# A change to a kernel

A Trainium2 kernel in raw Bass. Each change is traced through the code before it is run; then its result is given, and at the end why.

## The inputs

The reference program's inputs, by name, type and shape:

~~~text
L0_attn_hidden_states: float32 [2, 512, 256]
L0_attn_Wq: float32 [256, 2048]
L0_attn_Wk: float32 [256, 2048]
L0_attn_Wv: float32 [256, 2048]
L0_attn_Wo: float32 [2048, 256]
L0_attn_bo: float32 [256]
L0_ffn_router_w: float32 [256, 8]
L0_ffn_gate_w: float32 [8, 256, 256]
L0_ffn_up_w: float32 [8, 256, 256]
L0_ffn_down_w: float32 [8, 256, 256]
L0_ffn_shared_gate_w: float32 [256, 256]
L0_ffn_shared_up_w: float32 [256, 256]
L0_ffn_shared_down_w: float32 [256, 256]
L1_attn_Wqkv: float32 [256, 384]
L1_attn_bqkv: float32 [384]
L1_attn_Wo: float32 [256, 256]
L1_attn_bo: float32 [256]
L1_ffn_router_w: float32 [256, 8]
L1_ffn_gate_w: float32 [8, 256, 256]
L1_ffn_up_w: float32 [8, 256, 256]
L1_ffn_down_w: float32 [8, 256, 256]
L1_ffn_shared_gate_w: float32 [256, 256]
L1_ffn_shared_up_w: float32 [256, 256]
L1_ffn_shared_down_w: float32 [256, 256]
~~~

## The kernel

This version passes the check below. Parts that the changes do not touch are left out, as marked.

~~~python
from contextlib import ExitStack
import concourse.bass as bass
from concourse import mybir
F32 = mybir.dt.float32
F32R = mybir.dt.float32r
BF16 = mybir.dt.bfloat16
I32 = mybir.dt.int32
U32 = mybir.dt.uint32
ALU = mybir.AluOpType
ACT = mybir.ActivationFunctionType
AX = mybir.AxisListType
P = 128
B, S, D = 2, 512, 256
NT = B * S // P
TB = S // P
KC = D // P
EPS = 1e-5
INNER = 2048
SL = 512
NS = INNER // SL
CH = SL // P
HC = 64
E, F = 8, 256
FC = F // P
NR = NT + E - 1
NSF = 4
NU = NT + NR
def routed(u):
    return u - NSF if NSF <= u < NSF + NR else None
def shared_tile(u):
    return u if u < NSF else u - NR
NQ, NKV, HD = 32, 8, 8
GH = NQ // NKV
QKV = HD * (NQ + 2 * NKV)
KEND = HD * (NQ + NKV)
HW = 64
MAXAT = 6 * HD
VW = 32
NG = B * NKV
SCALE = float(1.0 / HD ** 0.5)
def build(nc, a, out, phases=4):
    ctx = ExitStack()
    with ctx:
        def sem(name):
            return ctx.enter_context(nc.semaphore(name))
        arena_at = [0]
        names = {}
        def at(name, shape, dt, where):
            n = 1
            for d in shape[1:]:
                n *= d
            size = n * (2 if dt == BF16 else 4)
            t = nc.alloc_sbuf_tensor_at(name, shape, dt, offset=where[0])
            where[0] += (size + 31) // 32 * 32
            assert where[0] <= LIMIT, (name, where[0], LIMIT, here[0])
            return t
        base = nc.sbuf_base
        LIMIT = nc.sbuf_usable_end
        fence = ctx.enter_context(nc.sbuf_tensor("arena", [P, (LIMIT - base - 256) // 4], F32))
# ... lines 60 to 64 left out
        xT = at("xT", [P, KC, B * S], F32, here)
        in_y, l1_in_y = [here[0]], [here[0]]
        y = at("y", [P, NT, D], F32, here)
        ident = at("ident", [P, P], F32, here)
# ... lines 69 to 152 left out
        qkv = at("qkv", [P, NT, QKV], F32, l1)
        part = [[at(f"part{b}_{i}", [P, TB, KEND], BF16, l1) for i in range(3)] for b in range(B)]
        oT = at("oT", [P, S], F32, l1)
        kT = [at(f"kT{b}", [P, NKV, 2, S], BF16, l1) for b in range(B)]
        assert l1[0] >= me[0]
        qs = [at(f"qs{b}", [P, TB, NQ, HW], BF16, l1) for b in range(B)]
        ks1 = at("ks1", [P, TB, NKV, 2, P], BF16, l1)
        vals = at("vals", [P, NT, NKV, VW], F32, l1)
        bqkv = at("bqkv", [P, QKV], F32, l1)
        wqkv = at("wqkv", [P, KC, QKV], F32, l1)
# ... lines 163 to 167 left out
        rest, ks = [rest0, rest1], [ks0, ks1]
        qT1 = [at(f"qT1_{i}", [P, 2, S], BF16, l1_in_y) for i in range(2)]
        qT2 = [at(f"qT2_{i}", [P, 2, S], BF16, l1_in_y) for i in range(2)]
        att = xn
        psum = ctx.enter_context(nc.psum_tensor("psum", [P, 8 * 512], F32))
        ps = [psum[:, i * 512:(i + 1) * 512] for i in range(8)]
        sorted_x = [nc.dram_tensor(f"sorted_x{l}", [NR * P, D], F32).ap() for l in range(2)]
        sorted_y = [nc.dram_tensor(f"sorted_y{l}", [NR * P, D], F32).ap() for l in range(2)]
# ... lines 176 to 182 left out
        xn_ready, xT_made, xT_ready = sem("xn_ready"), sem("xT_made"), sem("xT_ready")
# ... lines 184 to 198 left out
        def trio(name):
            return [sem(f"{name}{l}") for l in range(2)]
# ... lines 201 to 212 left out
        qkv_made, qkv_ready, turn_copied = (sem(n) for n in ("qkv_made", "qkv_ready", "turn_copied"))
        q_stacked, k_stacked = trio("q_stacked"), trio("k_stacked")
        ks0_consts, l1_consts, l1_loaded, part_ready = sem("ks0_consts"), sem("l1_consts"), sem("l1_loaded"), sem("part_ready")
# ... lines 216 to 221 left out
        def split_mm(o, lhs, rhs, start, stop, **kw):
            nc.tensor.matmul(o, lhs[0], rhs[0], start=start, stop=False, **kw)
            nc.tensor.matmul(o, lhs[0], rhs[1], start=False, stop=False, **kw)
            return nc.tensor.matmul(o, lhs[1], rhs[0], start=False, stop=stop, **kw)
        ORDER = [("K", b, t) for b in range(B) for t in range(TB)]
# ... lines 227 to 232 left out
        NP_ = len(ORDER)
        BY_ACT = [n for n in ORDER if n[0] in ("K", "G", "Q", "KVO")]
        BY_DVE = [n for n in ORDER if n[0] in ("K", "S", "KV", "N", "KVO", "BC")]
        BANKS = 4
        def made(s, n):
            return s * NP_ + ORDER.index(n) + 1
        def act_through(s, n):
            return s * len(BY_ACT) + BY_ACT.index(n) + 1
        def dve_through(s, n):
            return s * len(BY_DVE) + BY_DVE.index(n) + 1
        def bank(n):
            return ps[ORDER.index(n) % BANKS]
        acc = [[ps[4 + 2 * b + i] for i in range(2)] for b in range(B)]
        NORMS = 8
        def load(eng, dst, src, s):
            return eng.dma_start(dst, src).then_inc(s, 16)
        def sync_program(sp):
            xv = a["L0_attn_hidden_states"].rearrange("b (t p) d -> p (b t) d", p=P)
# ... lines 251 to 283 left out
        def small_loads(sp):
            for dst, name in ((bo0, "L0_attn_bo"), (bo1, "L1_attn_bo")):
                load(sp, dst[:], a[name].partition_broadcast(P), small_loaded)
            sp.wait_ge(consts, N_CONSTS)
            for l in range(2):
                load(sp, router[l][:, :, 0:E], a[f"L{l}_ffn_router_w"].rearrange("(c p) n -> p c n", p=P), small_loaded)
            for l in range(2):
                for i in range(NR):
                    load(sp, sorted_x[l][i * P:(i + 1) * P, :], zeros[:], zeroed)
        SMALL = 16 * 4
        def shared_loads(sp, l):
            pre = f"L{l}_ffn_"
            if l:
                sp.wait_ge(gu_made[0], NU)
                sp.wait_ge(d_made[0], NU)
            for i, n in enumerate(("gate", "up")):
                load(sp, shared_gu[:, :, i * F:(i + 1) * F], a[f"{pre}shared_{n}_w"].rearrange("(c p) f -> p c f", p=P),
                     shared_w[l])
            load(sp, shared_d[:], a[f"{pre}shared_down_w"].rearrange("(c p) f -> p c f", p=P), shared_w[l])
# ... lines 303 to 312 left out
            def fetch(r):
                if r >= 4:
                    sp.wait_ge(xgT_made[l], r - 3)
                load(sp, xg[r % 4][:], sorted_x[l][r * P:(r + 1) * P, :], xg_loaded[l][r % 4])
# ... lines 317 to 323 left out
        N_CONSTS = 13
# ... lines 325 to 327 left out
            def link(ins):
                count[0] += 1
                ins.then_inc(pool_chain, 1)
                pool.wait_ge(pool_chain, count[0])
# ... lines 332 to 365 left out
        def pool_rstd(pool, n):
            half = slice((n % 2) * TB, (n % 2 + 1) * TB)
            pool.wait_ge(consts, 3)
            pool.wait_ge(var_ready, 2 * (n + 1))
            nc.gpsimd.tensor_tensor(rstd[:, half], var[:, half], mhalf[:, half], ALU.pow).then_inc(rstd_ready, 1)
            pool.wait_ge(rstd_ready, 2 * n + 1)
            nc.gpsimd.tensor_tensor(shift[n // 2 % 2][:, half], nmean[n // 2 % 2][:, half], rstd[:, half],
                                    ALU.mult).then_inc(rstd_ready, 1)
        def pool_l1(pool):
            g = nc.gpsimd
            g.memset(vals[:], 0.0).then_inc(l1_consts, 1)
            g.memset(ks[1][:].bitcast(F32), 0.0).then_inc(l1_consts, 1)
            for b in range(B):
                g.memset(qs[b][:, :, :, MAXAT:HW].bitcast(F32), 0.0).then_inc(l1_consts, 1)
            pool.wait_ge(l1_consts, 4)
            for ver in range(2):
                at_ = ver * HW + MAXAT
                g.memset(ks[1][:, :, :, ver, at_:at_ + 3], 1.0).then_inc(l1_consts, 1)
            g.memset(vals[:, :, :, HD:HD + 1], 1.0).then_inc(l1_consts, 1)
        def pool_l0(pool, link):
            g = nc.gpsimd
            stage = {"k": (wk_f, wk_hi, wk_lo), "q": (wq_f, wq_hi, wq_lo)}
            def weight_lo(n, s):
                full, hi, lo = stage[n]
                if s:
                    pool.wait_ge(product, made(s - 1, (n.upper(), 1, TB - 1)))
                pool.wait_ge(w_hi_ready[n], s + 1)
                g.tensor_tensor(lo[:], full[:], hi[:].bitcast(F32), ALU.subtract).then_inc(w_lo_ready[n], 1)
            weight_lo("k", 0)
            for half in range(2):
                sl = slice(half * TB, (half + 1) * TB)
                pool.wait_ge(split_hi, half + 1)
                g.tensor_tensor(xn_lo[:, sl], xn[:, sl], xn_hi[:, sl].bitcast(F32), ALU.subtract).then_inc(split_lo, 1)
            weight_lo("q", 0)
            for s in range(NS):
                for b in range(B):
                    pool.wait_ge(dve_done, dve_through(s, ("K", b, TB - 1)))
                    hi, lo = k_hi[b][:].bitcast(F32), k_lo[b][:].bitcast(F32)
                    if s or b:
                        pool.wait_ge(product, made(s, ("S", 0, 0)) if b else made(s - 1, ("S", 1, 0)))
                    link(g.tensor_tensor(ksum_t[:], hi[:, 0:2], hi[:, 2:4], ALU.add))
                    link(g.tensor_tensor(rest_of(lo)[0], lo[:, 0], lo[:, 1], ALU.add))
                    link(g.tensor_tensor(ksum_t[:, 1], ksum_t[:, 0], ksum_t[:, 1], ALU.add))
                    link(g.tensor_tensor(ksum_t[:, 0], lo[:, 2], lo[:, 3], ALU.add))
                    link(g.tensor_tensor(ksum_t[:, 0], ksum_t[:, 0], ksum[:], ALU.add))
                    g.tensor_tensor(ksum[:], ksum_t[:, 0], ksum_t[:, 1], ALU.add).then_inc(ksum_ready, 1)
                if s + 1 < NS:
                    weight_lo("k", s + 1)
                    weight_lo("q", s + 1)
        def rest_of(_):
            return [ksum[:]]
# ... lines 417 to 432 left out
        def vector_program(dve):
            v = nc.vector
            count = [0]
            def link(ins):
                count[0] += 1
                ins.then_inc(dve_chain, 1)
                dve.wait_ge(dve_chain, count[0])
            def mark(ins):
                count[0] += 1
                ins.then_inc(dve_chain, 1)
            def settle():
                dve.wait_ge(dve_chain, count[0])
            dve.wait_ge(consts, 4)
            v.tensor_copy(identb[:], ident[:]).then_inc(const_casts, 1)
            for i in range(2):
                for j in range(2):
                    v.memset(same_head[i * HC:(i + 1) * HC, j * HC:(j + 1) * HC], float(i == j)).then_inc(const_casts, 1)
            def stats(src, half):
                tiles = range(half * TB, (half + 1) * TB)
                for t in tiles:
                    mark(v.bn_stats(stat[:, t, :], src[:, t, :]))
                settle()
                for t in tiles:
                    mark(v.bn_aggr(mv[:, t, :], stat[:, t, :]))
                settle()
                sl = slice(half * TB, (half + 1) * TB)
                v.tensor_scalar(var[:, sl], mv[:, sl, 1], EPS, None, ALU.add).then_inc(var_ready, 1)
                v.tensor_scalar(nmean[src is y][:, sl], mv[:, sl, 0], -1.0, None, ALU.mult).then_inc(var_ready, 1)
            def residual(p, make_y):
                for half in range(2):
# ... lines 463 to 479 left out
            def turn_lo(i):
                dve.wait_ge(xT_ready, i + 1)
                cols = slice(i * 256, (i + 1) * 256)
                v.tensor_tensor(xT_lo[:, :, cols], ps[i][:].rearrange("p (c n) -> p c n", c=KC),
                                xT_hi[:, :, cols].bitcast(F32), ALU.subtract).then_inc(xT_lo_ready, 1)
            for half in range(2):
                dve.wait_ge(x_loaded, 32)
# ... lines 487 to 501 left out
            def l0_y(b):
                dve.wait_ge(out_done, b + 1)
                for t in range(b * TB, (b + 1) * TB):
                    v.tensor_tensor(y[:, t, :], acc[b][t % TB // 2][:, t % 2 * D:(t % 2 + 1) * D], bo0[:],
                                    ALU.add).then_inc(y_ready, 1)
            residual(0, l0_y)
            for p in range(1, phases):
                make_y = dve_l1(dve, link, mark, settle) if p == 2 else dve_moe(dve, link, p // 2)
                residual(p, make_y)
        def dve_slice(dve, link, s):
            v = nc.vector
            def q_low(b, j):
                dve.wait_ge(q_hi_ready, (s * B + b) * CH + j + 1)
                v.tensor_tensor(q_lo[b][:, j], q[b][:, j], q_hi[b][:, j].bitcast(F32), ALU.subtract).then_inc(q_lo_ready, 1)
            for n in ORDER:
                kind, b, i = n
# ... lines 518 to 535 left out
                elif kind == "N":
                    v.tensor_scalar(rec[:], pt[:], 1e-6, None, ALU.max).then_inc(dve_done, 1)
                    dve.wait_ge(dve_done, dve_through(s, n))
                    link(v.reciprocal(rec[:], rec[:]))
                    link(v.tensor_copy(rec_hi[b][:], rec[:]))
                    v.tensor_tensor(rec_lo[b][:], rec[:], rec_hi[b][:].bitcast(F32),
                                    ALU.subtract).then_inc(rec_ready, 1)
                    continue
                elif kind == "KVO":
# ... lines 545 to 554 left out
        def dve_moe(dve, link, l):
# ... lines 556 to 562 left out
            dve.wait_ge(logits_read[l], 1)
            v.tensor_reduce(best[:], lg[:], AX.X, ALU.max).then_inc(best_ready[l], 1)
            dve.wait_ge(best_ready[l], 1)
            link(v.tensor_tensor(hot_f[:], lg[:], best[:].unsqueeze(2).to_broadcast([P, NT, E]), ALU.is_ge))
# ... lines 567 to 594 left out
            for i in range(NU + 2):
# ... lines 596 to 600 left out
                if i >= 2:
# ... lines 602 to 606 left out
                    dst = y_shared[:, shared_tile(u), :] if r is None else yr[r % 4][:]
                    v.tensor_copy(dst, ps[6 + u % 2][:, 0:D]).then_inc(yr_ready[l], 1)
            dve.wait_ge(yr_ready[l], NU)
            def moe_y(half):
                dve.wait_ge(gathered[l][half], 16 * TB)
                for t in range(half * TB, (half + 1) * TB):
                    v.tensor_tensor(y[:, t, :], y[:, t, :], y_shared[:, t, :], ALU.add).then_inc(y_ready, 1)
            return moe_y
        def scalar_program(act):
            def turn(p, i):
                act.wait_ge(xT_made, 4 * p + i + 1)
                cols = slice(i * 256, (i + 1) * 256)
                dst = xT_hi if p == 0 else xT
                nc.scalar.activation(dst[:, :, cols], ps[i][:].rearrange("p (c n) -> p c n", c=KC),
                                     ACT.Copy).then_inc(xT_ready, 1)
            def weight_hi(n, s):
                full, hi = {"k": (wk_f, wk_hi), "q": (wq_f, wq_hi)}[n]
                if s:
                    act.wait_ge(product, made(s - 1, (n.upper(), 1, TB - 1)))
                    act.wait_ge(w_lo_ready[n], s)
                act.wait_ge(w_loaded[n], 16 * (s + 1))
                nc.scalar.activation(hi[:], full[:], ACT.Copy).then_inc(w_hi_ready[n], 1)
            def normalise(p):
                for half in range(2):
                    act.wait_ge(rstd_ready, 2 * (4 * p + half + 1))
                    for t in range(half * TB, (half + 1) * TB):
                        nc.scalar.activation(xn[:, t, :], x[:, t, :], ACT.Identity, bias=shift[0][:, t:t + 1],
                                             scale=rstd[:, t:t + 1]).then_inc(xn_ready, 1)
                    if p:
                        turn(p, 2 * half)
                        turn(p, 2 * half + 1)
            def complete(p):
                for t in range(NT):
                    if p == phases - 1:
                        act.wait_ge(last_summed, t + 1)
                        act.wait_ge(rstd_ready, 2 * (4 * p + 2 + t // TB + 1))
                    nc.scalar.activation(x[:, t, :], x[:, t, :], ACT.Identity,
                                         bias=shift[1][:, t:t + 1]).then_inc(x_summed, 1)
# ... lines 645 to 675 left out
            for p in range(1, phases):
# ... lines 677 to 682 left out
                if p == 1 and phases > 2:
# ... lines 684 to 688 left out
                    for ver in range(2):
                        at_ = ver * HW + MAXAT
                        nc.scalar.activation(ks0[:, :, :, ver, at_:at_ + 3], ones[:, 0:TB * NKV * 3].rearrange(
                            "p (t g i) -> p t g i", t=TB, g=NKV), ACT.Copy).then_inc(ks0_consts, 1)
            complete(phases - 1)
        def act_moe(act, l):
# ... lines 695 to 718 left out
            def turn_x(p):
                if p == 0:
                    pe.wait_ge(consts, 4)
                for i in range(4):
                    for t in (2 * i, 2 * i + 1):
                        pe.wait_ge(xn_ready, NT * p + t + 1)
                        for c in range(KC):
                            last = nc.tensor.transpose(ps[i][:, c * 256 + t % 2 * P:c * 256 + (t % 2 + 1) * P],
                                                       xn[:, t, c * P:(c + 1) * P], ident[:])
                    last.then_inc(xT_made, 1)
# ... lines 729 to 738 left out
        def pe_slice(pe, s):
            mm = nc.tensor.matmul
            def out_mm(b, t, j, passes):
                o = acc[b][t // 2][:, t % 2 * D:(t % 2 + 1) * D]
                tok = slice(t * P, (t + 1) * P)
                return split_mm(o, (q_hi[b][:, j, tok], q_lo[b][:, j, tok]), (kvo_hi[b][:, j], kvo_lo[b][:, j]),
                                start=(s == 0 and j == 0 and t % 2 == 0), stop=(s == NS - 1 and j == CH - 1),
                                skip_group_check=True)
            for pos, n in enumerate(ORDER):
                kind, b, i = n
                prev = pos - BANKS if pos >= BANKS else max(q_ for q_ in range(NP_) if q_ % BANKS == pos)
                ps_ = s if pos >= BANKS else s - 1
                if ps_ >= 0:
                    pn = ORDER[prev]
                    if pn in BY_DVE:
                        pe.wait_ge(dve_done, dve_through(ps_, pn))
                    else:
                        pe.wait_ge(act_done, act_through(ps_, pn))
                pt = bank(n)
                if kind == "K":
                    if (b, i) == (0, 0):
                        pe.wait_ge(w_lo_ready["k"], s + 1)
                    tok = slice((b * TB + i) * P, (b * TB + i + 1) * P)
                    for c in range(KC):
                        last = split_mm(pt[:], (xT_hi[:, c, tok], xT_lo[:, c, tok]), (wk_hi[:, c], wk_lo[:, c]),
                                        c == 0, c == KC - 1)
                elif kind == "Q":
                    if (b, i) == (0, 0):
                        pe.wait_ge(w_lo_ready["q"], s + 1)
                    ch, tok = slice(i * P, (i + 1) * P), slice(b * S, (b + 1) * S)
                    for c in range(KC):
                        last = split_mm(pt[:], (wq_hi[:, c, ch], wq_lo[:, c, ch]), (xT_hi[:, c, tok], xT_lo[:, c, tok]),
                                        c == 0, c == KC - 1)
                elif kind == "G":
                    if s == 0:
                        pe.wait_ge(split_lo, b + 1)
                    ch = slice(i * P, (i + 1) * P)
                    for t in range(TB):
                        pe.wait_ge(dve_done, dve_through(s, ("K", b, t)))
                        last = split_mm(pt[:], (xn_hi[:, b * TB + t, ch], xn_lo[:, b * TB + t, ch]),
                                        (k_hi[b][:, t], k_lo[b][:, t]), t == 0, t == TB - 1)
                elif kind == "S":
                    pe.wait_ge(ksum_ready, s * B + b + 1)
                    for j in range(CH):
                        last = mm(pt[:, j * P:(j + 1) * P], ksum[:, j * P:(j + 1) * P], ones[:], start=True, stop=True)
                elif kind == "KV":
                    pe.wait_ge(w_loaded["v"], 16 * (s + 1))
                    pe.wait_ge(act_done, act_through(s, ("G", b, KC - 1)))
                    for j in range(CH):
                        ch = slice(j * P, (j + 1) * P)
                        for c in range(KC):
                            last = mm(pt[:, ch], wv_f[:, c, ch], kx[:, c, ch], start=(c == 0), stop=(c == KC - 1))
                elif kind == "N":
                    pe.wait_ge(dve_done, dve_through(s, ("S", b, 0)))
                    pe.wait_ge(act_done, act_through(s, ("Q", b, CH - 1)))
                    for j in range(CH):
                        last = mm(pt[j * 32:(j + 1) * 32, :], nk[b][:, j], q[b][:, j], start=True, stop=True)
                elif kind == "KVO":
                    pe.wait_ge(w_loaded["o"], 16 * (s + 1))
                    pe.wait_ge(dve_done, dve_through(s, ("KV", b, 0)))
                    for j in (2 * i, 2 * i + 1):
                        last = mm(pt[:, j % 2 * D:(j % 2 + 1) * D], kv[b][:, j], wo_f[:, j], start=True, stop=True)
                else:
                    if b:
                        if i == 0:
                            pe.wait_ge(q_lo_ready, (s * B) * CH + CH)
                            pe.wait_ge(dve_done, dve_through(s, ("KVO", 0, 1)))
                        for j in range(CH):
                            last = out_mm(0, i, j, 3)
                        if s == NS - 1 and i == TB - 1:
                            last.then_inc(out_done, 1)
                    pe.wait_ge(rec_ready, s * B + b + 1)
                    mm(pt[:], pick_r[:, i], rec_hi[b][:], start=True, stop=False)
                    last = mm(pt[:], pick_r[:, i], rec_lo[b][:], start=False, stop=True)
                last.then_inc(product, 1)
            pe.wait_ge(dve_done, dve_through(s, ("KVO", 1, 1)))
# ... lines 815 to 820 left out
        def pe_moe(pe, l):
            mm = nc.tensor.matmul
            if l == 0:
                pe.wait_ge(small_loaded, SMALL)
            pe.wait_ge(y_ready, (2 * l + 1) * NT)
            for c in range(KC):
                for j in range(4):
                    pe.wait_ge(xT_ready, 4 * (2 * l + 1) + j + 1)
                    last = mm(ps[6][j * 32:(j + 1) * 32, 0:2 * P], router[l][:, c], xT[:, c, j * 2 * P:(j + 1) * 2 * P],
                              start=(c == 0), stop=(c == KC - 1), skip_group_check=True)
            last.then_inc(logits_made[l], 1)
            pe.wait_ge(lgT_ready[l], 1)
            for i in range(2):
                last = nc.tensor.transpose(ps[6][:, (2 + i) * P:(3 + i) * P], lgT[:, i * P:(i + 1) * P], ident[:])
            last.then_inc(logits_made[l], 1)
            def ranks():
                pe.wait_ge(hot_ready[l], 1)
                for t in range(NT):
                    o = ps[7][:, t * E:(t + 1) * E]
                    for j in range(t):
                        mm(o, onesb[:], hot[:, j], start=(j == 0), stop=False)
                    mm(o, below[:], hot[:, t], start=(t == 0), stop=True)
                for j in range(NT):
                    last = mm(ps[7][:, NT * E:(NT + 1) * E], onesb[:], hot[:, j], start=(j == 0), stop=(j == NT - 1))
                last.then_inc(rank_made[l], 1)
            def gate_up(u):
# ... lines 847 to 849 left out
                if r is None:
# ... lines 851 to 853 left out
                    for c in range(KC):
                        last = mm(ps[2 + u % 2][:], xT[:, c, t * P:(t + 1) * P], shared_gu[:, c],
                                  start=(c == 0), stop=(c == KC - 1))
                else:
                    if r == 0:
                        pe.wait_ge(moe_w[l], 16 * 3 * E)
                    pe.wait_ge(xgT_ready[l], r + 1)
                    for c in range(KC):
                        last = mm(ps[2 + u % 2][:], xgT[r % 2][:, c], w_gu[:, bass.ds(experts[r], 1), c, :],
                                  start=(c == 0), stop=(c == KC - 1))
                last.then_inc(gu_made[l], 1)
            def turn_h(u):
                pe.wait_ge(h_ready[l], u + 1)
                if u >= 2:
                    pe.wait_ge(hT_ready[l], u - 1)
                for c in range(FC):
                    last = nc.tensor.transpose(ps[4 + u % 2][:, c * P:(c + 1) * P], h[u % 2][:, c * P:(c + 1) * P], ident[:])
                last.then_inc(hT_made[l], 1)
            def turn_rows(r):
                pe.wait_ge(xg_loaded[l][r % 4], 16 * (r // 4 + 1))
                if r >= 2:
                    pe.wait_ge(xgT_ready[l], r - 1)
                for c in range(KC):
                    last = nc.tensor.transpose(ps[r % 2][:, c * P:(c + 1) * P], xg[r % 4][:, c * P:(c + 1) * P], ident[:])
                last.then_inc(xgT_made[l], 1)
            def down(u):
                r = routed(u)
                pe.wait_ge(hT_ready[l], u + 1)
                if u == 0:
                    pe.wait_ge(logits_read[l], 1)
                elif u == 1:
                    pe.wait_ge(rank_read[l], 1)
                else:
                    pe.wait_ge(yr_ready[l], u - 1)
                for c in range(FC):
                    w = shared_d[:, c] if r is None else w_d[:, bass.ds(experts[r], 1), c, :]
                    last = mm(ps[6 + u % 2][:, 0:D], hT[u % 2][:, c], w, start=(c == 0), stop=(c == FC - 1))
                last.then_inc(d_made[l], 1)
            experts = {}
            for i in range(NU + 2):
                if i == 0:
                    ranks()
                if i < NU:
                    gate_up(i)
                if 1 <= i <= NU:
                    turn_h(i - 1)
                r = i + 2 - NSF
                if 0 <= r < NR:
                    if r == 0:
                        pe.wait_ge(expert_ready[l], 1)
                        for k in range(NR):
                            experts[k] = pe.value_load(expert[0:1, k:k + 1], min_val=0, max_val=E - 1)
                    turn_rows(r)
                if i >= 2:
                    down(i - 2)
        STEPS = NG * TB
        LAG = 7
        K1_AT = (15, 16, 19, 20, 23, 24, 27, 28)
        def turns_at(c):
            items = []
            if c < TB:
                items.append(("k", 0, TB + c))
            if c in K1_AT:
                items.append(("k", 1, K1_AT.index(c)))
            if c % TB == 0 and c // TB + 1 < NG:
                items.append(("q1", 0, c // TB + 1))
            if c % TB == 1 and 0 <= (c - 5) // TB < NG:
                items.append(("q2", 0, (c - 5) // TB))
            if c % TB == 2 and 0 <= (c - 14) // TB < NG:
                items.append(("o", 0, (c - 14) // TB))
            return items
        END = STEPS + 12
        FIRST = [("k", 0, t) for t in range(TB)] + [("q1", 0, 0)]
        TURNS = FIRST + [x_ for c_ in range(END) for x_ in turns_at(c_)]
        BY_READER = {"act": [x_ for x_ in TURNS if x_[0] != "o"], "dve": [x_ for x_ in TURNS if x_[0] == "o"]}
        def turn_no(what):
            return TURNS.index(what) + 1
        def wait_read(eng, what):
            if what[0] == "o":
                eng.wait_ge(att_ready, BY_READER["dve"].index(what) + 1)
            else:
                eng.wait_ge(turn_copied, BY_READER["act"].index(what) + 1)
        def act_l1(act):
            def copy_turn(what):
                kind, b, i = what
                act.wait_ge(turned, turn_no(what))
                bank7 = ps[7].bitcast(BF16)
                if kind == "k":
                    half, t = i // TB, i % TB
                    dst, src = kT[b][:, half * 4:half * 4 + 4, :, t * P:(t + 1) * P], bank7.rearrange(
                        "p (g w n) -> p g w n", g=4, w=2)
                else:
                    dst, src = (qT1 if kind == "q1" else qT2)[i % 2][:], bank7.rearrange("p (i n) -> p i n", i=2)
                nc.scalar.activation(dst, src, ACT.Copy).then_inc(turn_copied, 1)
            for i, (at_, n) in enumerate(((0, 3), (3, 2), (5, 1))):
                act.wait_ge(part_ready, i + 1)
                for t in range(TB):
                    stack_queries(nc.scalar, 0, t, i, at_, n).then_inc(q_stacked[0], 1)
            for what in FIRST:
                copy_turn(what)
            for c in range(END):
                d = c - LAG
                if 0 <= d < STEPS:
                    if d >= 3:
                        act.wait_ge(av_done, d - 2)
                for j in range(GH):
                    if j == 2:
                        for what in turns_at(c):
                            if what[0] != "o":
                                copy_turn(what)
                    if 0 <= d < STEPS:
                        act.wait_ge(s2_made, d * GH + j + 1)
                        nc.scalar.activation(pr[d % 3][:, j], ps[4 + j % 2], ACT.Exp, scale=SCALE).then_inc(exp_ready, 1)
            for t in range(NT):
                act.wait_ge(attT_made, t + 1)
                nc.scalar.activation(xT[:, :, t * P:(t + 1) * P],
                                     ps[t % 4][:, 0:D].rearrange("p (c n) -> p c n", c=KC), ACT.Copy).then_inc(attT_ready, 1)
        def stack_queries(eng, b, t, i, at_, n):
            dst = qs[b][:, t, :, at_ * HD:(at_ + n) * HD].rearrange("p h (n d) -> p h n d", d=HD)
            src = part[b][i][:, t, 0:NQ * HD].rearrange("p (h d) -> p h d", d=HD).unsqueeze(2).to_broadcast([P, NQ, n, HD])
            if eng is nc.scalar:
                return eng.activation(dst, src, ACT.Copy)
            return eng.tensor_copy(dst, src)
        def stack_keys(eng, b, ver, at_, i):
            return eng.tensor_copy(ks[b][:, :, :, ver, ver * HW + at_ * HD:ver * HW + (at_ + 1) * HD],
                                   part[b][i][:, :, NQ * HD:].rearrange("p t (g d) -> p t g d", d=HD))
        KEY_PARTS = (0, 1, 2, 0, 1, 0)
        def pool_l1_loop(pool, link):
            g = nc.gpsimd
            b = 1
            def split(i, t):
                src = qkv[:, b * TB + t, 0:KEND] if i == 0 else rest[b][i - 1][:, t]
                link(g.tensor_copy(part[b][i][:, t], src))
                if i < 2:
                    link(g.tensor_tensor(rest[b][i][:, t], src, part[b][i][:, t], ALU.subtract))
            work = [lambda i=i, t=t: split(i, t) for i in range(3) for t in range(TB)]
            work += [lambda ver=ver, at_=at_, i=i: stack_keys(g, b, ver, at_, i).then_inc(k_stacked[b], 1)
                     for ver in range(2) for at_, i in enumerate(KEY_PARTS)]
            work += [lambda t=t, i=i, at_=at_, n=n: stack_queries(g, b, t, i, at_, n).then_inc(q_stacked[b], 1)
                     for i, (at_, n) in enumerate(((0, 3), (3, 2), (5, 1))) for t in range(TB)]
            pool.wait_ge(qkv_ready, NT)
            for n in range(NG):
                for _ in range(12 if n == 0 else 6):
                    if work:
                        work.pop(0)()
                bb, gg = n // NKV, n % NKV
                pool.wait_ge(max_read, (n + 1) * TB * 2)
                to = [qs[bb][:, :, gg * GH:(gg + 1) * GH, MAXAT + i] for i in range(3)]
                m = mx[n % 2]
                link(g.tensor_copy(to[0], m[:]))
                link(g.tensor_tensor(mr[0][:], m[:], to[0], ALU.subtract))
                link(g.tensor_copy(to[1], mr[0][:]))
                link(g.tensor_tensor(mr[1][:], mr[0][:], to[1], ALU.subtract))
                g.tensor_copy(to[2], mr[1][:]).then_inc(max_ready, 1)
        def pe_l1(pe):
            mm = nc.tensor.matmul
            pe.wait_ge(l1_loaded, 48)
            for t in range(NT):
                pe.wait_ge(xT_ready, 4 * 2 + t // 2 + 1)
                if t >= 3:
                    pe.wait_ge(qkv_ready, t - 2)
                for c in range(KC):
                    last = mm(ps[4 + t % 3][:, 0:QKV], xT[:, c, t * P:(t + 1) * P], wqkv[:, c],
                              start=(c == 0), stop=(c == KC - 1))
                last.then_inc(qkv_made, 1)
            def turn(what):
                n = TURNS.index(what)
                if n:
                    wait_read(pe, TURNS[n - 1])
                kind, b, i = what
                if kind == "o":
                    pe.wait_ge(oT_ready, i + 1)
                    for t in range(TB):
                        last = nc.tensor.transpose(ps[7][:, t * P:(t + 1) * P], oT[:, t * P:(t + 1) * P], ident[:])
                elif kind == "k":
                    pe.wait_ge(k_stacked[b], 2 * len(KEY_PARTS))
                    half, t = i // TB, i % TB
                    for k in range(8):
                        last = nc.tensor.transpose(ps[7].bitcast(BF16)[:, k * P:(k + 1) * P],
                                                   ks[b][:, t, half * 4 + k // 2, k % 2, :], identb[:])
                else:
                    b, g = i // NKV, i % NKV
                    pe.wait_ge(q_stacked[b], 3 * TB)
                    if kind == "q2":
                        pe.wait_ge(max_ready, i + 1)
                    for k in range(2):
                        for t in range(TB):
                            last = nc.tensor.transpose(
                                ps[7].bitcast(BF16)[:, (k * TB + t) * P:(k * TB + t + 1) * P],
                                qs[b][:, t, GH * g + 2 * k:GH * g + 2 * k + 2, :].rearrange("p h w -> p (h w)"), identb[:])
                last.then_inc(turned, 1)
            def scores1(c, i):
                n, t = c // TB, c % TB
                b, g = n // NKV, n % NKV
                if 2 * c + i >= 2:
                    pe.wait_ge(max_read, 2 * c + i - 1)
                if t == 0 and i == 0:
                    wait_read(pe, ("q1", 0, n))
                    if g in (0, NKV // 2):
                        wait_read(pe, ("k", b, TB - 1 if g == 0 else 2 * TB - 1))
                for ver in range(2):
                    last = mm(ps[2 * i + ver], qT1[n % 2][:, i, t * P:(t + 1) * P], kT[b][:, g, ver, :],
                              start=True, stop=True)
                last.then_inc(s1_made, 1)
            def scores2(d, i):
                n, kc = d // TB, d % TB
                b, g = n // NKV, n % NKV
                if kc == 0 and i == 0:
                    wait_read(pe, ("q2", 0, n))
                for ver in range(2):
                    k = d * GH + 2 * i + ver
                    if k >= 2:
                        pe.wait_ge(exp_ready, k - 1)
                    mm(ps[4 + ver], kT[b][:, g, ver, kc * P:(kc + 1) * P], qT2[n % 2][:, i, :], start=True,
                       stop=True).then_inc(s2_made, 1)
            def weigh(d):
                n, kc = d // TB, d % TB
                b, g = n // NKV, n % NKV
                pe.wait_ge(exp_ready, (d + 1) * GH)
                if kc == 0 and n:
                    pe.wait_ge(oT_ready, n)
                for j in range(GH):
                    last = mm(ps[6][j * VW:(j + 1) * VW, :], vals[:, b * TB + kc, g, :], pr[d % 3][:, j],
                              start=(kc == 0), stop=(kc == TB - 1), skip_group_check=True)
                last.then_inc(av_done, 1)
            for what in FIRST:
                turn(what)
            pe.wait_ge(qkv_ready, NT)
            for c in range(END):
                d = c - LAG
                if c < STEPS:
                    scores1(c, 0)
                if 0 <= d < STEPS:
                    scores2(d, 0)
                for what in turns_at(c):
                    turn(what)
                if 0 <= d - 1 < STEPS and (d - 1) % TB:
                    weigh(d - 1)
                if c < STEPS:
                    scores1(c, 1)
                if 0 <= d < STEPS:
                    scores2(d, 1)
                if 0 <= d - 1 < STEPS and (d - 1) % TB == 0:
                    weigh(d - 1)
            for t in range(NT + 1):
                if t < NT:
                    pe.wait_ge(att_ready, NG)
                    if t >= 4:
                        pe.wait_ge(attT_ready, t - 3)
                    for c in range(KC):
                        last = nc.tensor.transpose(ps[t % 4][:, c * P:(c + 1) * P], xn[:, t, c * P:(c + 1) * P], ident[:])
                    last.then_inc(attT_made, 1)
                if t:
                    u = t - 1
                    pe.wait_ge(attT_ready, u + 1)
                    if u >= 4:
                        pe.wait_ge(y_ready, 2 * NT + u - 3)
                    for c in range(KC):
                        last = mm(ps[4 + u % 4][:, 0:D], xT[:, c, u * P:(u + 1) * P], wo1[:, c],
                                  start=(c == 0), stop=(c == KC - 1))
                    last.then_inc(proj_made, 1)
        def dve_l1(dve, link, mark, settle):
            v = nc.vector
            dve.wait_ge(l1_loaded, 48)
            def take(t):
                dve.wait_ge(qkv_made, t + 1)
                v.tensor_tensor(qkv[:, t, :], ps[4 + t % 3][:, 0:QKV], bqkv[:], ALU.add).then_inc(qkv_ready, 1)
            for t in range(TB):
                take(t)
            dve.wait_ge(qkv_ready, TB)
            dve.wait_ge(l1_consts, 7)
            dve.wait_ge(ks0_consts, 3)
            src = qkv[:, 0:TB, 0:KEND]
            for i in range(3):
                v.tensor_copy(part[0][i][:], src).then_inc(part_ready, 1)
                dve.wait_ge(part_ready, i + 1)
                if i < 2:
                    link(v.tensor_tensor(rest[0][i][:], src, part[0][i][:], ALU.subtract))
                    src = rest[0][i][:]
                take(TB + i)
            take(NT - 1)
            for ver in range(2):
                for at_, i in enumerate(KEY_PARTS):
                    stack_keys(v, 0, ver, at_, i).then_inc(k_stacked[0], 1)
            dve.wait_ge(qkv_ready, NT)
            mark(v.tensor_copy(vals[:, :, :, 0:HD], qkv[:, :, KEND:QKV].rearrange("p t (g d) -> p t g d", d=HD)))
            settle()
            def maximum(c, i):
                n, t = c // TB, c % TB
                dve.wait_ge(s1_made, 2 * c + i + 1)
                if t == 0 and n >= 2:
                    dve.wait_ge(max_ready, n - 1)
                v.tensor_reduce(mx[n % 2][:, t, 2 * i:2 * i + 2], psum[:, i * 1024:(i + 1) * 1024].rearrange(
                    "p (h n) -> p h n", h=2), AX.X, ALU.max, negate=True).then_inc(max_read, 1)
            def outputs(n):
                b, g = n // NKV, n % NKV
                dve.wait_ge(turned, turn_no(("o", 0, n)))
                o = ps[7].rearrange("p (t h w) -> p t h w", t=TB, h=GH)
                link(v.reciprocal(dn[:], o[:, :, :, HD]))
                for t in range(TB):
                    ins = v.tensor_tensor(
                        xn[:, b * TB + t, g * GH * HD:(g + 1) * GH * HD].rearrange("p (h d) -> p h d", d=HD),
                        o[:, t, :, 0:HD], dn[:, t, :].unsqueeze(2).to_broadcast([P, GH, HD]), ALU.mult)
                    if t < TB - 1:
                        mark(ins)
                    else:
                        ins.then_inc(att_ready, 1)
            for c in range(END):
                if c % TB == 0 and c >= 12 and (c - 12) // TB < NG:
                    n = (c - 12) // TB
                    dve.wait_ge(av_done, (n + 1) * TB)
                    v.tensor_copy(oT[:], ps[6]).then_inc(oT_ready, 1)
                if c < STEPS:
                    maximum(c, 0)
                if c % TB == 3 and 0 <= (c - 15) // TB < NG:
                    outputs((c - 15) // TB)
                if c < STEPS:
                    maximum(c, 1)
            def l1_y(half):
                for t in range(half * TB, (half + 1) * TB):
                    dve.wait_ge(proj_made, t + 1)
                    v.tensor_tensor(y[:, t, :], ps[4 + t % 4][:, 0:D], bo1[:], ALU.add).then_inc(y_ready, 1)
            return l1_y
        @block.sync
        def _(eng):
            sync_program(eng)
        @block.gpsimd
        def _(eng):
            gpsimd_program(eng)
        @block.vector
        def _(eng):
            vector_program(eng)
        @block.scalar
        def _(eng):
            scalar_program(eng)
        @block.tensor
        def _(eng):
            tensor_program(eng)
_INS = ['L0_attn_hidden_states', 'L0_attn_Wq', 'L0_attn_Wk', 'L0_attn_Wv', 'L0_attn_Wo', 'L0_attn_bo',
        'L0_ffn_router_w', 'L0_ffn_gate_w', 'L0_ffn_up_w', 'L0_ffn_down_w', 'L0_ffn_shared_gate_w',
        'L0_ffn_shared_up_w', 'L0_ffn_shared_down_w', 'L1_attn_Wqkv', 'L1_attn_bqkv', 'L1_attn_Wo', 'L1_attn_bo',
        'L1_ffn_router_w', 'L1_ffn_gate_w', 'L1_ffn_up_w', 'L1_ffn_down_w', 'L1_ffn_shared_gate_w',
        'L1_ffn_shared_up_w', 'L1_ffn_shared_down_w']
def kernel(**inputs):
    import numpy as np
    import concourse.bacc as bacc
    from concourse.bass_utils import run_bass_kernel_spmd
    nc = bacc.Bacc("TRN2", target_bir_lowering=False, num_devices=1)
    arrays, args = {}, {}
    for name in _INS:
        arr = np.ascontiguousarray(inputs[name])
        arrays[f"in_{name}"] = arr
        args[name] = nc.dram_tensor(f"in_{name}", arr.shape, mybir.dt.from_np(arr.dtype), kind="ExternalInput").ap()
    out = nc.dram_tensor("out_x", (B, S, D), F32, kind="ExternalOutput").ap()
    build(nc, args, out)
    r = run_bass_kernel_spmd(nc, [arrays], core_ids=[0])
    return r.results[0]["out_x"]
~~~

## The check

Each version is built for the chip and then run in the instruction-level simulator with its race detector on. The run must end, and the outputs must be finite and agree with the reference within bounds. A version can fail by a data race, a semaphore race, a deadlock, NaN or inf, wrong values, a read of memory that it has not written, or a refusal by the build. The simulator fills memory that was never written with NaN and refuses most reads of bytes that still belong to an earlier tile.

## Change 1, to the kernel above

~~~diff
--- before.py
+++ after.py
@@ -908,7 +908,8 @@
                     down(i - 2)
         STEPS = NG * TB
         LAG = 7
-        K1_AT = (15, 16, 19, 20, 23, 24, 27, 28)
+        QKV_BANK = (4, 5, 6, 0, 1, 2, 3, 4)
+        K1_AT = (19, 20, 23, 24, 35, 36, 39, 40)
         def turns_at(c):
             items = []
             if c < TB:
@@ -928,6 +929,9 @@
         BY_READER = {"act": [x_ for x_ in TURNS if x_[0] != "o"], "dve": [x_ for x_ in TURNS if x_[0] == "o"]}
         def turn_no(what):
             return TURNS.index(what) + 1
+        def turn_bank(n):
+            return ps[(7, 5, 6, 7, 5)[n] if n < len(FIRST) else 7]
+        LAST_IN_BANK = {3: 0, 4: 1, 5: 3}
         def wait_read(eng, what):
             if what[0] == "o":
                 eng.wait_ge(att_ready, BY_READER["dve"].index(what) + 1)
@@ -937,22 +941,27 @@
             def copy_turn(what):
                 kind, b, i = what
                 act.wait_ge(turned, turn_no(what))
-                bank7 = ps[7].bitcast(BF16)
+                turned_ = turn_bank(TURNS.index(what)).bitcast(BF16)
                 if kind == "k":
                     half, t = i // TB, i % TB
-                    dst, src = kT[b][:, half * 4:half * 4 + 4, :, t * P:(t + 1) * P], bank7.rearrange(
+                    dst, src = kT[b][:, half * 4:half * 4 + 4, :, t * P:(t + 1) * P], turned_.rearrange(
                         "p (g w n) -> p g w n", g=4, w=2)
                 else:
-                    dst, src = (qT1 if kind == "q1" else qT2)[i % 2][:], bank7.rearrange("p (i n) -> p i n", i=2)
+                    dst, src = (qT1 if kind == "q1" else qT2)[i % 2][:], turned_.rearrange("p (i n) -> p i n", i=2)
                 nc.scalar.activation(dst, src, ACT.Copy).then_inc(turn_copied, 1)
-            for i, (at_, n) in enumerate(((0, 3), (3, 2), (5, 1))):
-                act.wait_ge(part_ready, i + 1)
+            def query_stack(hh, i):
+                act.wait_ge(part_ready, 3 * hh + i + 1)
                 for t in range(TB):
-                    stack_queries(nc.scalar, 0, t, i, at_, n).then_inc(q_stacked[0], 1)
-            for what in FIRST:
+                    stack_queries(nc.scalar, 0, t, i, HALVES[hh]).then_inc(q_stacked[0], 1)
+            for i in range(3):
+                query_stack(0, i)
+                copy_turn(FIRST[i])
+            for what in FIRST[3:]:
                 copy_turn(what)
             for c in range(END):
                 d = c - LAG
+                if c < 6 and c % 2 == 1:
+                    query_stack(1, c // 2)
                 if 0 <= d < STEPS:
                     if d >= 3:
                         act.wait_ge(av_done, d - 2)
@@ -968,9 +977,14 @@
                 act.wait_ge(attT_made, t + 1)
                 nc.scalar.activation(xT[:, :, t * P:(t + 1) * P],
                                      ps[t % 4][:, 0:D].rearrange("p (c n) -> p c n", c=KC), ACT.Copy).then_inc(attT_ready, 1)
-        def stack_queries(eng, b, t, i, at_, n):
-            dst = qs[b][:, t, :, at_ * HD:(at_ + n) * HD].rearrange("p h (n d) -> p h n d", d=HD)
-            src = part[b][i][:, t, 0:NQ * HD].rearrange("p (h d) -> p h d", d=HD).unsqueeze(2).to_broadcast([P, NQ, n, HD])
+        HALVES = (slice(0, NQ // 2), slice(NQ // 2, NQ))
+        QUERY_AT = ((0, 3), (3, 2), (5, 1))
+        def stack_queries(eng, b, t, i, heads=slice(0, NQ)):
+            at_, n = QUERY_AT[i]
+            nh = heads.stop - heads.start
+            dst = qs[b][:, t, heads, at_ * HD:(at_ + n) * HD].rearrange("p h (n d) -> p h n d", d=HD)
+            src = part[b][i][:, t, heads.start * HD:heads.stop * HD].rearrange(
+                "p (h d) -> p h d", d=HD).unsqueeze(2).to_broadcast([P, nh, n, HD])
             if eng is nc.scalar:
                 return eng.activation(dst, src, ACT.Copy)
             return eng.tensor_copy(dst, src)
@@ -989,11 +1003,11 @@
             work = [lambda i=i, t=t: split(i, t) for i in range(3) for t in range(TB)]
             work += [lambda ver=ver, at_=at_, i=i: stack_keys(g, b, ver, at_, i).then_inc(k_stacked[b], 1)
                      for ver in range(2) for at_, i in enumerate(KEY_PARTS)]
-            work += [lambda t=t, i=i, at_=at_, n=n: stack_queries(g, b, t, i, at_, n).then_inc(q_stacked[b], 1)
-                     for i, (at_, n) in enumerate(((0, 3), (3, 2), (5, 1))) for t in range(TB)]
+            work += [lambda t=t, i=i: stack_queries(g, b, t, i).then_inc(q_stacked[b], 1)
+                     for i in range(3) for t in range(TB)]
             pool.wait_ge(qkv_ready, NT)
             for n in range(NG):
-                for _ in range(12 if n == 0 else 6):
+                for _ in range(6):
                     if work:
                         work.pop(0)()
                 bb, gg = n // NKV, n % NKV
@@ -1009,37 +1023,38 @@
             mm = nc.tensor.matmul
             pe.wait_ge(l1_loaded, 48)
             for t in range(NT):
-                pe.wait_ge(xT_ready, 4 * 2 + t // 2 + 1)
-                if t >= 3:
-                    pe.wait_ge(qkv_ready, t - 2)
+                pe.wait_ge(xT_ready, 4 * 2 + (t // 2 + 1 if t < 3 else max(t // 2 + 1, t % 7 - 2 if t < 7 else 4)))
+                if t >= 7:
+                    pe.wait_ge(qkv_ready, t - 6)
                 for c in range(KC):
-                    last = mm(ps[4 + t % 3][:, 0:QKV], xT[:, c, t * P:(t + 1) * P], wqkv[:, c],
+                    last = mm(ps[QKV_BANK[t]][:, 0:QKV], xT[:, c, t * P:(t + 1) * P], wqkv[:, c],
                               start=(c == 0), stop=(c == KC - 1))
                 last.then_inc(qkv_made, 1)
             def turn(what):
                 n = TURNS.index(what)
-                if n:
-                    wait_read(pe, TURNS[n - 1])
+                if n >= 3:
+                    wait_read(pe, TURNS[LAST_IN_BANK.get(n, n - 1)])
+                into = turn_bank(n)
                 kind, b, i = what
                 if kind == "o":
                     pe.wait_ge(oT_ready, i + 1)
                     for t in range(TB):
-                        last = nc.tensor.transpose(ps[7][:, t * P:(t + 1) * P], oT[:, t * P:(t + 1) * P], ident[:])
+                        last = nc.tensor.transpose(into[:, t * P:(t + 1) * P], oT[:, t * P:(t + 1) * P], ident[:])
                 elif kind == "k":
                     pe.wait_ge(k_stacked[b], 2 * len(KEY_PARTS))
                     half, t = i // TB, i % TB
                     for k in range(8):
-                        last = nc.tensor.transpose(ps[7].bitcast(BF16)[:, k * P:(k + 1) * P],
+                        last = nc.tensor.transpose(into.bitcast(BF16)[:, k * P:(k + 1) * P],
                                                    ks[b][:, t, half * 4 + k // 2, k % 2, :], identb[:])
                 else:
                     b, g = i // NKV, i % NKV
-                    pe.wait_ge(q_stacked[b], 3 * TB)
+                    pe.wait_ge(q_stacked[b], 3 * TB * (2 if b == 0 and g >= NKV // 2 else 1))
                     if kind == "q2":
                         pe.wait_ge(max_ready, i + 1)
                     for k in range(2):
                         for t in range(TB):
                             last = nc.tensor.transpose(
-                                ps[7].bitcast(BF16)[:, (k * TB + t) * P:(k * TB + t + 1) * P],
+                                into.bitcast(BF16)[:, (k * TB + t) * P:(k * TB + t + 1) * P],
                                 qs[b][:, t, GH * g + 2 * k:GH * g + 2 * k + 2, :].rearrange("p h w -> p (h w)"), identb[:])
                 last.then_inc(turned, 1)
             def scores1(c, i):
@@ -1117,24 +1132,34 @@
             dve.wait_ge(l1_loaded, 48)
             def take(t):
                 dve.wait_ge(qkv_made, t + 1)
-                v.tensor_tensor(qkv[:, t, :], ps[4 + t % 3][:, 0:QKV], bqkv[:], ALU.add).then_inc(qkv_ready, 1)
+                v.tensor_tensor(qkv[:, t, :], ps[QKV_BANK[t]][:, 0:QKV], bqkv[:], ALU.add).then_inc(qkv_ready, 1)
             for t in range(TB):
                 take(t)
             dve.wait_ge(qkv_ready, TB)
+            keys = slice(NQ * HD, KEND)
+            src = qkv[:, 0:TB, keys]
+            for i in range(3):
+                link(v.tensor_copy(part[0][i][:, :, keys], src))
+                if i < 2:
+                    link(v.tensor_tensor(rest[0][i][:, :, keys], src, part[0][i][:, :, keys], ALU.subtract))
+                    src = rest[0][i][:, :, keys]
             dve.wait_ge(l1_consts, 7)
             dve.wait_ge(ks0_consts, 3)
-            src = qkv[:, 0:TB, 0:KEND]
-            for i in range(3):
-                v.tensor_copy(part[0][i][:], src).then_inc(part_ready, 1)
-                dve.wait_ge(part_ready, i + 1)
-                if i < 2:
-                    link(v.tensor_tensor(rest[0][i][:], src, part[0][i][:], ALU.subtract))
-                    src = rest[0][i][:]
-                take(TB + i)
-            take(NT - 1)
             for ver in range(2):
                 for at_, i in enumerate(KEY_PARTS):
                     stack_keys(v, 0, ver, at_, i).then_inc(k_stacked[0], 1)
+            def query_step(hh, k):
+                i, cols = k // 2, slice(HALVES[hh].start * HD, HALVES[hh].stop * HD)
+                src = qkv[:, 0:TB, cols] if i == 0 else rest[0][i - 1][:, :, cols]
+                if k % 2 == 0:
+                    v.tensor_copy(part[0][i][:, :, cols], src).then_inc(part_ready, 1)
+                    dve.wait_ge(part_ready, 3 * hh + i + 1)
+                else:
+                    link(v.tensor_tensor(rest[0][i][:, :, cols], src, part[0][i][:, :, cols], ALU.subtract))
+            for k in range(5):
+                query_step(0, k)
+                if k < NT - TB:
+                    take(TB + k)
             dve.wait_ge(qkv_ready, NT)
             mark(v.tensor_copy(vals[:, :, :, 0:HD], qkv[:, :, KEND:QKV].rearrange("p t (g d) -> p t g d", d=HD)))
             settle()
@@ -1169,6 +1194,8 @@
                     outputs((c - 15) // TB)
                 if c < STEPS:
                     maximum(c, 1)
+                if c < 5:
+                    query_step(1, c)
             def l1_y(half):
                 for t in range(half * TB, (half + 1) * TB):
                     dve.wait_ge(proj_made, t + 1)
~~~

### Trace

1. The diff, hunk by hunk.
- `QKV_BANK` and `K1_AT`: the PSUM banks of the eight QKV products, and the steps at which batch-1 keys are turned.
- `turn_bank`, `LAST_IN_BANK`: the first five turns use banks 7, 5, 6, 7, 5; later ones use bank 7.
- `act_l1`: `copy_turn` reads `turn_bank`; query stacking is split into `HALVES`, interleaved with FIRST and steps 1, 3, 5; `part_ready` thresholds become 1..6.
- `stack_queries`: takes a head slice, with `QUERY_AT`.
- `pool_l1_loop`: six work items per n instead of twelve at n=0.
- `pe_l1`: new waits before QKV, before turns, and on `q_stacked`.
- `dve_l1`: keys split first, queries by halves, takes reordered, second half inside the c loop.

2. QKV banks. Does any product overwrite an unread bank? The products t=0,1,2 use banks 4,5,6 as before. At t=3 (bank 0), the PE waits for `xT_ready` 8+max(2,1)=10, and the read of bank 0 by `turn(2, 0)` is number 9. At t=4 (bank 1) it waits for 8+3, needing 10. At t=5 (bank 2) it waits for 8+max(3,3)=11, exactly the read of bank 2. At t=6 (bank 3) it waits for 8+4=12, exactly the read of bank 3. At t=7 (bank 4) it waits for 12 and `qkv_ready` 1, so `take(0)` has left bank 4. The xT columns need t//2+1, which every maximum covers. No product meets an unread bank.

3. Does `take` follow the same table? `ps[QKV_BANK[t]]` after `qkv_made >= t+1` reads the matching bank. Takes 0..3 come first, then takes 4..7 after `query_step(0, 0..3)`. Product 7 needs only take 0, so no cycle forms. A sum of 384 columns fits one bank.

4. FIRST banks. Turn 0 writes bank 7. Turn 1 writes bank 5, last read by `take(1)`; turn 2 writes bank 6, last read by `take(2)`. Neither has a read wait, because of `if n >= 3`. What orders them? Both wait for `k_stacked[0]` 12. The DVE increments that only after `dve.wait_ge(qkv_ready, TB)`, hence after takes 0..3 completed. That orders both. Remaining takes read banks 1..4, never 5, 6 or 7.

5. Turn 3 (bank 7) waits for turn 0's copy; turn 4 (bank 5) for turn 1's copy; turn 5 (bank 7) for turn 3's copy. From turn 6, each waits for its predecessor in bank 7. The tuple `(7, 5, 6, 7, 5)` agrees with {3:0, 4:1, 5:3}. ACT uses the same function through `TURNS.index(what)`.

6. Do later users collide? `scores1(0, ...)` uses banks 0..3 after `qkv_ready` NT, which includes takes 3..6. `scores2(0, 0)` writes banks 4 and 5 after the read of ("q2",0,0), whose `turn_copied` count is above five, so bank 5 was copied; take 7 released bank 4. `weigh(0)` writes bank 6 later still, with turn 2 copied.

7. Key split on the DVE. `link(v.tensor_copy(part..., src))` waits for completion, then the linked subtraction makes the remainder. For i=0,1,2 every next source is complete; `stack_keys` reads finished columns 256..319. The writes now precede the `l1_consts` and `ks0_consts` waits. Do they need them? Those waits guard constants in `vals`, `qs`, `ks1` and `ks0`; stacking still follows both. The `part` region may reuse MoE bytes, but the DVE has passed `residual(1, ...)` for both halves, including both `gathered` waits, and `qkv` lies in the same l1 chain and is already written there.

8. Query split. Half 0 covers columns 0:128, half 1 128:256. k=0 writes `part[0][0]` and waits `part_ready` 3*hh+1; k=1 links `rest[0][0]`; k=2 reads it; k=3 links `rest[0][1]`; k=4 reads it and reaches 3*hh+3. Five calls per half suffice. Every column of `part[0][i]` is written under that name before ACT's read: half 0 at 1,2,3, half 1 at 4,5,6. ACT's threshold `3 * hh + i + 1` agrees.

9. Overlap across engines: the DVE writes half 1 and ACT reads half 0 of `part[0][i]` in disjoint columns. ACT writes heads 16..31, columns below MAXAT, while the PE reads heads 0..15 and Pool writes max columns from MAXAT. ACT's bytes are disjoint from those of the PE and of Pool. Shapes: dst [P,16,n,8], src [P,16,n,8].

10. `q_stacked[0]`. Half 0 gives 3*4=12, half 1 another 12. The PE waits 12 for g<4, whose heads are 4g..4g+3 ≤ 15, and 24 for g≥4. Batch 1 stays at 12 whole-head operations. All batch-0 increments come from ACT in queue order, so 12 cannot include half 1 while half 0 is missing.

11. Does ACT's early waiting stop anything? ACT at c=1 needs `part_ready` 4, made after `maximum(0, 1)`. That needs `scores1(0, 1)`, behind the turns of c=0, which need copies ACT makes at c=0. At c=3 it needs 5 from the DVE at c=2; at c=5 it needs 6 from c=4, where the PE's turn needs ACT's c=3 copy. Every dependency points backwards. Group 4's q1 turn is at c=12, after 24 is reached at c=5. In FIRST, ACT stacks three times, and its copies 0..2 need only key turns; the q1 turn gets its 12 before copies 2 and 3. No cycle appears.

12. Pool pacing. There are 36 items: splits 0..11, keys 12..23, queries 24..35. Six per n finishes keys in n=3, which starts after `max_read` 24 (c=11); the first batch-1 key turn is c=19. Queries finish in n=5, after `max_read` 40 (c=19); q1 for n=8 turns at c=28. No later Pool result is demanded too soon.

13. `K1_AT`. Keys (1,0..3) are turned by c=24; scores use them at c=32, waiting on index TB-1. Keys (1,4..7) are turned at 35,36,39,40, needed at c=48, waiting on index 7. At c=19 the previous turn is the "o" of c=18; the DVE reads it in `outputs` before `maximum(19, 1)`, after `maximum(19, 0)` whose scores the PE already issued. The same holds at 23, 35 and 39.

14. Lifetime of `rest[0]`: it now lasts until the DVE's c=4, past the first write of `qT1`. Its allocation lies in the left-out lines 69 to 152, so overlap with `qT1`, `qT2` or `kT` cannot be settled from print. Both `kT` and `part` come from `l1` consecutively and do not overlap. `rest0` is a residual uncertainty only.

15. Weighing. The bank table, thresholds and pacing all close. The riskiest printed access is the unwaited turn into banks 5 and 6, closed by `pe.wait_ge(k_stacked[b], 2 * len(KEY_PARTS))` together with `dve.wait_ge(qkv_ready, TB)`. The longer life of `rest[0]` is the remaining doubt. The forecast is a pass.

Verdict before the run: it passes the check (chance of passing: 77 in 100).

### Result

The version passed the check.

## Why change 1 passed

A near version deadlocked:

~~~text
DeadlockException: Deadlock detected!
simulate(): machine quiescent with 31 timeline(s) still parked — deadlock:
  core 0 I-1830: parked on SemWait { wait: SyncWait { sync_type: semaphore, id: 214, ant_name: Some("s1_made"), wait_mode: sem_ge_imm, wait_value: Some(2), wait_reg: None }, receive_overhead_ns: 7 }
  core 0 I-3188: parked on SemWait { wait: SyncWait { sync_type: semaphore, id: 212, ant_name: Some("part_ready"), wait_mode: sem_ge_imm, wait_value: Some(4), wait_reg: None }, receive_overhead_ns: 8 }
[cut]
~~~

From that version to this one:

~~~diff
--- before.py
+++ after.py
@@ -961,5 +961,5 @@
             for c in range(END):
                 d = c - LAG
-                if c < 6 and c % 2 == 0:
+                if c < 6 and c % 2 == 1:
                     query_stack(1, c // 2)
                 if 0 <= d < STEPS:
~~~

The place most easily broken is the loop between ACT and DVE at the first steps. `query_stack(1, 0)` waits for `part_ready` 4, which DVE gives in `query_step(1, 0)`, after `maximum(0, 1)` at c=0. That maximum waits for `s1_made` 2, from `scores1(0, 1)`. PE issues it only after the turns of c=0, and the second of these, turn 6 from 0, waits for the copy of turn 5. ACT makes that copy at `j == 2` of its own c=0.

With `c % 2 == 0`, ACT stood at `part_ready` 4 before that copy, so the ring closed. The message prints two parked waits, `part_ready` 4 and `s1_made` 2. By the code these are ACT and DVE. The PE wait, likely `turn_copied` 6, is not in the printed part.

With `if c < 6 and c % 2 == 1:` ACT makes the copies of c=0 first and asks for 4, 5 and 6 at c=1, 3 and 5, while DVE supplies them at c=0, 2 and 4. The deciding rule comes from the code: each engine takes its waits in program order, and none may precede work that its own supplier needs.

The trace in hindsight. The forecast was right, and step 11 decided it: it follows the same chain of `part_ready` 4, `maximum(0, 1)`, `scores1(0, 1)` and the copies of c=0. Its figures for c=3 and c=5 recount correctly.

Step 14 is false in "Both `kT` and `part` come from `l1` consecutively": `oT` is allocated between them. They still do not overlap, since all three take from the one cursor.

Step 7's claim about `residual` and the `gathered` waits rested partly on left-out lines. Step 14 left the place of `rest0` open. The passing run settles both doubts for the simulator's check, not for a chip.

To carry over. When work of one engine is moved into a pipelined loop and another engine waits for it there, trace the first trips: the wait must come after every copy that the supplier's own step needs, through all engines in between.
